# A change to a kernel

A Trainium2 kernel in raw Bass. Each change is traced through the code before it is run; then its result is given, and at the end why.

## The inputs

From the reference program:

~~~python
kernel_name = 'mk_adaln_ffn_d2_seqx_r4_3d198b'
~~~

The reference program's inputs, by name, type and shape:

~~~text
x: float32 [32, 64, 1024]
cond_128: float32 [32, 128]
fside_S_0: float32 [64]
L0_cond_W0: float32 [128, 128]
L0_cond_b0: float32 [128]
L0_cond_W1: float32 [128, 128]
L0_cond_b1: float32 [128]
L0_cond_W2: float32 [128, 8]
L0_cond_b2: float32 [8]
L0_cond_weight: float32 [8, 64, 64, 1]
L0_cond_bias_k: float32 [8, 64]
L0_ffn_weight: float32 [1024, 1024]
L0_ffn_bias: float32 [1024]
L0_ffn_gate_w: float32 [8, 1024]
L0_ffn_in_channel_scale: float32 [8, 1024]
L0_ffn_out_channel_scale: float32 [8, 1024]
L1_cond_weight: float32 [64, 16, 9]
L1_cond_c_weight: float32 [64, 128]
L1_ffn_W: float32 [1024, 1024]
L1_ffn_b: float32 [1024]
L1_ffn_Wq: float32 [256, 1024]
L1_ffn_Wk: float32 [256, 1024]
L1_ffn_A: float32 [8, 16, 1024]
L1_ffn_Bm: float32 [8, 1024, 16]
~~~

## The kernel

This version passes the check below. Parts that the changes do not touch are left out, as marked.

~~~python
from contextlib import ExitStack
import concourse.bass as bass
from concourse import mybir
F32 = mybir.dt.float32
F32R = mybir.dt.float32r
ALU = mybir.AluOpType
ACT = mybir.ActivationFunctionType
AX = mybir.AxisListType
P = 128
B, S, H = 32, 64, 1024
TILES = B * S // P
PAIRS = TILES // 2
L8 = H // P
HALF = 512
E = 8
K8 = 8
R = 16
DK = 32
GROUPS, CG, TAPS = 4, 16, 9
NBG = 2 * GROUPS
# ... lines 21 to 36 stand in the diff
    ctx_row = rows_dram[1:2].rearrange("a b s -> a (b s)")
    ctx = ExitStack()
    with ctx:
        def sb(name, shape, dt=F32):
            return ctx.enter_context(nc.sbuf_tensor(name, shape, dt))
        def sem(name):
            return ctx.enter_context(nc.semaphore(name))
        def sems(name):
            return [sem(f"{name}{p}") for p in range(2)]
        cst = sb("cst", [P, C_END])
        rws = sb("rws", [64, R_END])
# ... lines 48 to 61 stand in the diff
        routing_t = sb("routing_t", [64, P], F32R)
        gate = sb("gate", [P, 64])
        qk = sb("qk", [P, 2, NQK // 2])
        wh = sb("wh", [P, NA])
        wh_t = sb("wh_t", [P, 2, P], F32R)
        hid = sb("hid", [P, 2, B])
        att = sb("att", [B, 64])
        att_t = sb("att_t", [K8, B])
        tok_rows = sb("tok_rows", [B, 2, S])
        signs = late[:, :].rearrange("p (c n) -> p c n", c=L8)
        wlate_s = late[:, :].rearrange("p (a c n) -> p a c n", a=2, c=L8)
        y_t = work[:, 0, :].rearrange("p (c t) -> p c t", c=L8)
        os_sb = work[:, 1, :]
        resid = work[:, 2:4, :]
        mix_w = work[0:K8, :, :].rearrange("k a n -> k (a n)").rearrange("k (o i) -> k o i", o=S)
# ... lines 77 to 82 stand in the diff
        rows_loaded = sem("rows_loaded")
        mix_loaded = sem("mix_loaded")
        scales_loaded = sem("scales_loaded")
        bias0_loaded = sem("bias0_loaded")
        bias1_loaded = sem("bias1_loaded")
        x_loaded = sems("x_loaded")
        aggb_loaded = sems("aggb_loaded")
        ctx_loaded = sems("ctx_loaded")
        stage_loaded = sems("stage_loaded")
        stage_hi = sems("stage_hi")
        stage_lo = sems("stage_lo")
# ... lines 94 to 110 left out
        y_biased = sem("y_biased")
        logits_done = sem("logits_done")
# ... lines 113 to 120 left out
        routing_copied = sem("routing_copied")
        in_scale_done = sem("in_scale_done")
        out_scale_done = sem("out_scale_done")
        u_ready = sem("u_ready")
        u_hi = sem("u_hi")
        u_lo = sem("u_lo")
        ffn0_done = sem("ffn0_done")
        out_scale_ready = sem("out_scale_ready")
        scaled = sem("scaled")
        xb_ready = sem("xb_ready")
        x1_ready = sem("x1_ready")
# ... lines 132 to 139 stand in the diff
        z_lo = sem("z_lo")
        qk_done = sem("qk_done")
        k_copied = sem("k_copied")
        qk_mult = sem("qk_mult")
        scores_ready = sem("scores_ready")
        score_max = sem("score_max")
        score_exp = sem("score_exp")
        score_rcp = sem("score_rcp")
        weights_ready = sem("weights_ready")
        lora_done = sem("lora_done")
        wh_ready = sem("wh_ready")
        wh_turned = sem("wh_turned")
# ... lines 152 to 157 stand in the diff
        resid_loaded = sems("resid_loaded")
        resid_ready = sem("resid_ready")
        out_ready = sem("out_ready")
        out_stored = sems("out_stored")
        block = ctx.enter_context(nc.Block())
        def tile_rows(dram, t):
            return dram[bass.ds(t * P, P), :]
        @block.sync
        def _(sp):
            def load_x(i, p):
                sp.dma_start(xs[:, p, :], tile_rows(x, 2 * i + p)).then_inc(x_loaded[p], 16)
            def load_row(row, i, p, loaded):
                src = row[0:1, bass.ds((2 * i + p) * P, P)]
                sp.dma_start(row_bc[:, p, :], src.broadcast_to([P, P])).then_inc(loaded[p], 16)
            def load_stage(p, src, n):
                sp.dma_start(stage[:, p, 0:n], src).then_inc(stage_loaded[p], 16)
            sp.dma_start(cst[:, :], consts).then_inc(consts_loaded, 16)
            sp.dma_start(rws[:, :], rows).then_inc(rows_loaded, 16)
            sp.dma_start(work[0:K8, :, :].rearrange("k a n -> k (a n)"), mix).then_inc(mix_loaded, 16)
            sp.dma_start(bias_bc[0:64, :], scales).then_inc(scales_loaded, 16)
            load_x(0, 0)
            load_x(0, 1)
            for c in range(2):
                load_stage(c, wsign[:, c, :], H)
            sp.wait_ge(scale_ready, 1)
            sp.dma_start(bias_bc[:, :], bias0.broadcast_to([P, H])).then_inc(bias0_loaded, 16)
            sp.wait_ge(tok_rows_ready, 2)
            sp.dma_start(rows_dram.rearrange("a b s -> b a s"), tok_rows[:, :, :]).then_inc(rows_stored, 16)
            sp.wait_ge(rows_stored, 16)
            load_row(aggb_row, 0, 0, aggb_loaded)
            load_row(aggb_row, 0, 1, aggb_loaded)
# ... lines 189 to 195 stand in the diff
            def step0(i, p):
                both = 4 * i + 2 * p + 2
                sp.wait_ge(xb_ready, both)
                sp.wait_ge(y_biased, both)
                load_x(i + 1, p)
                load_row(aggb_row, i + 1, p, aggb_loaded)
# ... lines 202 to 208 stand in the diff
                sp.wait_ge(stage_lo[0], i + 1)
                load_stage(0, wearly[:, bass.ds(i + 1, 1), :].rearrange("p a n -> p (a n)"), NW)
                step0(i, 1)
            last = PAIRS - 1
            for p in range(2):
                sp.wait_ge(y_biased, 4 * last + 2 * p + 2)
                load_row(ctx_row, 0, p, ctx_loaded)
            def load_raw(i, p):
                sp.wait_ge(x1_stored[p], 16 * (i + 1))
                src = tile_rows(x1_dram, 2 * i + p).rearrange("(n c) (l q) -> l c n q", c=CG, l=L8)
                half = L8 // 2
                for lo in range(2):
                    for l in range(half):
                        part = (lo * half + l) * CG
                        at = 1 - lo
                        sp.dma_start(raw[part:part + CG, p, :, at:at + P],
                                     src[(1 - lo) * half + l]).then_inc(raw_loaded[p], 16)
            sp.wait_ge(pads_zeroed, 2)
            load_raw(0, 0)
# ... lines 228 to 241 stand in the diff
            for p in range(2):
                sp.wait_ge(x1_stored[p], 16 * PAIRS)
                load_resid(0, p)
            def store_out(i, p, both):
                sp.wait_ge(out_ready, both)
                sp.dma_start(tile_rows(out, 2 * i + p), resid[:, p, :]).then_inc(out_stored[p], 16)
# ... lines 248 to 254 stand in the diff
                    store_out(i, p, both)
                    sp.wait_ge(out_stored[p], 16 * (i + 1))
                    load_resid(i + 1, p)
            store_out(last, 0, 4 * last + 2)
            for h in range(2):
                sp.wait_ge(out_ready, 4 * last + 3 + h)
                cols = slice(h * HALF, (h + 1) * HALF)
                sp.dma_start(tile_rows(out, TILES - 1)[:, cols], resid[:, 1, cols]).then_inc(out_stored[1], 16)
# ... lines 263 to 265 left out
        def _(pe):
            mm = nc.tensor.matmul
            pe.wait_ge(consts_loaded, 16)
            mm(bank[0][:, 0:B], cst[:, C_W0:C_W0 + P], cst[:, C_CT:C_CT + B], start=True, stop=True).then_inc(mlp_done, 1)
            mm(bank[1][0:B, 0:S], cst[:, C_CT:C_CT + B], cst[:, C_CW:C_CW + S], start=True, stop=True).then_inc(ctx_done, 1)
            pe.wait_ge(mlp_act, 1)
            mm(bank[0][:, B:2 * B], cst[:, C_W1:C_W1 + P], hid[:, 0, :], start=True, stop=True).then_inc(mlp_done, 1)
            pe.wait_ge(mlp_act, 2)
            mm(bank[2][0:B, 0:K8], hid[:, 1, :], cst[:, C_W2:C_W2 + K8], start=True, stop=True).then_inc(mlp_done, 1)
# ... lines 275 to 278 left out
            mm(bank[0][0:B, 0:S], att_t[:, :], rws[0:K8, R_BK:R_BK + S], start=True, stop=True).then_inc(aggb_done, 1)
            pe.wait_ge(mix_loaded, 16)
            for o in range(S):
                k, at = 4 + o // 16, (o % 16) * B
                if o < S - 1:
                    last = mm(bank[k][:, at:at + B], mix_w[:, o:o + 2, :].rearrange("k o i -> k (o i)"), att_t[:, :],
                              start=True, stop=True)
                else:
                    mm(bank[k][0:64, at:at + B], mix_w[:, o, :], att_t[:, :], start=True, stop=True)
                    last = mm(bank[k][64:128, at:at + B], mix_w[:, 0, :], att_t[:, :], start=True, stop=True)
                if o % 16 == 15:
                    last.then_inc(agg_done, 1)
            def product_y(i, p):
                pe.wait_ge(x_loaded[p], 16 * (i + 1))
                for h in range(2):
                    for c in range(4):
                        at = (4 * h + c) * P
# ... lines 296 to 320 stand in the diff
            def ffn0_step(i, p, k, first_tile=False):
                h, c, a = k // 16, k % 16 // 2, k % 2
                if k in (0, 8):
                    pe.wait_ge(u_hi, 4 * i + 2 * p + 1 + k // 8)
                    pe.wait_ge(u_lo, 4 * i + 2 * p + 1 + k // 8)
                if k % 16 == 0 and not first_tile:
                    pe.wait_ge(scaled, 4 * i + 2 * p - 1 + h)
# ... lines 328 to 363 stand in the diff
                period0(i, 0, i, 1)
# ... lines 365 to 411 stand in the diff
                    pe.wait_ge(late_hi, 4)
# ... lines 413 to 433 stand in the diff
            pe.wait_ge(out_scale_ready, 2 * TILES)
            period1(0, 0, 0, 1, True)
            def gates(i, p):
                pe.wait_ge(qk_mult, 2 * i + p)
                pe.wait_ge(z_biased, 4 * i + 2 * p + 2)
            gates(0, 1)
            period1(0, 1, 1, 0)
            with pe.Fori(1, PAIRS - 1) as i:
                for p in range(2):
                    gates(i, p)
                    pe.wait_ge(out_ready, 4 * i + 2 * p - 2)
                    period1(i, p, i + p, 1 - p)
            gates(last_i, 0)
            pe.wait_ge(out_ready, 4 * last_i - 2)
            period1(last_i, 0, last_i, 1)
            gates(last_i, 1)
            pe.wait_ge(out_ready, 4 * last_i)
            period1(last_i, 1, None, None)
        @block.scalar
        def _(act):
            do = nc.scalar.activation
            for k in range(2):
                act.wait_ge(mlp_done, k + 1)
                do(hid[:, k, :], bank[0][:, k * B:(k + 1) * B], ACT.Gelu,
                   bias=cst[:, C_B0 + k:C_B0 + k + 1]).then_inc(mlp_act, 1)
            act.wait_ge(att_step, 2)
            do(att[:, 16:16 + K8], att[:, 0:K8], ACT.Exp, bias=att[:, 8:9], accum_out=att[:, 9:10]).then_inc(att_exp, 1)
            act.wait_ge(scales_loaded, 16)
            do(scale_w[:, :], bias_bc[0:64, :], ACT.Copy).then_inc(scale_hi, 1)
            def sign_chunk(c):
                p = c % 2
                act.wait_ge(stage_loaded[p], 16 * (c // 2 + 1))
                do(signs[:, c, :], stage[:, p, 0:H], ACT.Sign).then_inc(stage_hi[p], 1)
                if c + 2 < L8:
                    act.wait_ge(stage_hi[p], c // 2 + 1)
                    act.dma_start(stage[:, p, 0:H], wsign[:, c + 2, :]).then_inc(stage_loaded[p], 16)
            for c in range(L8):
                sign_chunk(c)
            def gate_exps(i, p):
                act.wait_ge(gate_max, 2 * i + p + 1)
                do(gate[:, 8:16], bank[2][:, 0:E], ACT.Exp, bias=gate[:, 0:1], accum_out=gate[:, 1:2]).then_inc(gate_exp, 1)
            def copy_routing(i, p):
                act.wait_ge(routing_turned, 2 * i + p + 1)
                do(routing_t[:, :], bank[3][0:64, 0:P], ACT.Copy).then_inc(routing_copied, 1)
            def round_parts(i, p, ready, done, cols, halves=(0, 1)):
                for h in halves:
                    act.wait_ge(ready, 4 * i + 2 * p + h + 1)
                    do(cols(parts[:, p, 0], h), cols(y_t, h), ACT.Copy).then_inc(done, 1)
            by_block = lambda a, h: a[:, 4 * h:4 * h + 4, :]
            by_token = lambda a, h: a[:, :, 64 * h:64 * h + 64]
            def copy_out_scale(i, p, reused):
                for h in range(2):
# ... lines 486 to 488 left out
                    do(os_sb[:, h * HALF:(h + 1) * HALF], bank[6 + h][:, :], ACT.Copy).then_inc(out_scale_ready, 1)
            def round_stage(p, n, loaded, dst):
                act.wait_ge(stage_loaded[p], loaded)
                do(dst, stage[:, p, 0:n], ACT.Copy).then_inc(stage_hi[p], 1)
            def tile0(i, p, reused=True, fresh=False):
                gate_exps(i, p)
                copy_routing(i, p)
                if not fresh:
                    act.wait_ge(ffn0_done, 4 * i + 2 * p - 2)
# ... lines 498 to 526 stand in the diff
                do(gate[:, 16:24], gate[:, 24:32], ACT.Exp, bias=gate[:, 2:3], scale=float(DK) ** -0.5,
                   accum_out=gate[:, 3:4]).then_inc(score_exp, 1)
                if ni is not None:
                    round_parts(ni, q, z_biased, z_hi, by_token, (0,))
                act.wait_ge(wh_turned, 2 * i + p + 1)
# ... lines 532 to 545 stand in the diff
            dve.wait_ge(rows_loaded, 16)
            dve.wait_ge(ctx_done, 1)
            v.tensor_tensor(tok_rows[:, 1, :], bank[1][0:B, 0:S], rws[0:B, R_FS:R_FS + S], ALU.add).then_inc(tok_rows_ready, 1)
            dve.wait_ge(mlp_done, 3)
            v.tensor_tensor(att[:, 0:K8], bank[2][0:B, 0:K8], rws[0:B, R_B2:R_B2 + K8], ALU.add).then_inc(att_step, 1)
            dve.wait_ge(att_step, 1)
            v.tensor_reduce(att[:, 8:9], att[:, 0:K8], AX.X, ALU.max, negate=True).then_inc(att_step, 1)
            dve.wait_ge(att_exp, 1)
# ... lines 554 to 561 left out
            v.tensor_scalar(scale_w[:, :], scale_w[:, :].bitcast(F32), rws[:, R_SG:R_SG + 1], None,
                            ALU.mult).then_inc(scale_signed, 1)
            dve.wait_ge(scale_signed, 1)
            v.scalar_tensor_tensor(scale_w[:, :], bias_bc[0:64, :], rws[:, R_LO:R_LO + 1], scale_w[:, :].bitcast(F32),
# ... lines 566 to 568 left out
            for k in range(4):
                dve.wait_ge(agg_done, k + 1)
                src = bank[4 + k][0:64, :].rearrange("p (o b) -> p b o", b=B)
                v.tensor_copy(agg_bo[0:64, 0::2, 16 * k:16 * k + 16], src[:, 0::2, :]).then_inc(agg_ready, 1)
                src = bank[4 + k][64:128, :].rearrange("p (o b) -> p b o", b=B)
                n = 16 if k < 3 else 15
                ins = v.tensor_copy(agg_bo[64:128, 1::2, 16 * k + 1:16 * k + 1 + n], src[:, 1::2, 0:n])
                if k == 3:
                    ins = v.tensor_copy(agg_bo[64:128, 1::2, 0:1], src[:, 1::2, 15:16])
                ins.then_inc(agg_ready, 1)
            def add_mix_bias(i, p, first_tile=False):
                dve.wait_ge(aggb_loaded[p], 16 * (i + 1))
                if not first_tile:
                    dve.wait_ge(u_lo, 4 * i + 2 * p)
                for h in range(2):
                    dve.wait_ge(y_done, 4 * i + 2 * p + h + 1)
                    v.tensor_tensor(y_t[:, 4 * h:4 * h + 4, :], bank[h][:, :].rearrange("p (c t) -> p c t", c=4),
                                    row_bc[:, p:p + 1, :].broadcast_to([P, 4, P]), ALU.add).then_inc(y_biased, 1)
            def route(i, p):
                t1 = 2 * i + p + 1
                dve.wait_ge(logits_done, t1)
                v.tensor_reduce(gate[:, 0:1], bank[2][:, 0:E], AX.X, ALU.max, negate=True).then_inc(gate_max, 1)
# ... lines 591 to 596 left out
                prob = gate[:, 32:40].rearrange("p (a b e) -> p a b e", a=1, b=1).broadcast_to([P, 2, 2, E])
                v.tensor_copy(routing[:, 0:2, 0:2, :], prob).then_inc(routing_hi, 1)
                dve.wait_ge(routing_hi, t1)
                v.tensor_tensor(routing[:, 0:2, 2:4, :], prob, routing[:, 0:2, 0:2, :].bitcast(F32),
                                ALU.subtract).then_inc(routing_ready, 1)
            def scale_in(i, p):
                for h in range(2):
                    dve.wait_ge(in_scale_done, 4 * i + 2 * p + h + 1)
                    y_h = y_t[:, 4 * h:4 * h + 4, :]
                    v.tensor_tensor(y_h, bank[2 + h][:, :].rearrange("p (c t) -> p c t", c=4), y_h,
                                    ALU.mult).then_inc(u_ready, 1)
            def take_rest(i, p, rounded, done, cols, halves=(0, 1)):
                for h in halves:
                    dve.wait_ge(rounded, 4 * i + 2 * p + h + 1)
                    v.tensor_tensor(cols(parts[:, p, 1], h), cols(y_t, h), cols(parts[:, p, 0], h).bitcast(F32),
                                    ALU.subtract).then_inc(done, 1)
            def scale_out(i, p, h):
                dve.wait_ge(ffn0_done, 4 * i + 2 * p + h + 1)
                dve.wait_ge(out_scale_ready, 4 * i + 2 * p + h + 1)
                o = os_sb[:, h * HALF:(h + 1) * HALF]
                v.tensor_tensor(o, bank[4 + h][:, :], o, ALU.mult).then_inc(scaled, 1)
            by_block = lambda a, h: a[:, 4 * h:4 * h + 4, :]
            by_token = lambda a, h: a[:, :, 64 * h:64 * h + 64]
            def period0(i, p, ni, q, last_y=False):
                add_mix_bias(ni, q)
                if last_y:
                    v.memset(raw[0:64, :, :, 0:1], 0.0).then_inc(pads_zeroed, 1)
                    v.memset(raw[64:128, :, :, P:NB], 0.0).then_inc(pads_zeroed, 1)
                route(ni, q)
                scale_out(i, p, 0)
                scale_in(ni, q)
                take_rest(ni, q, u_hi, u_lo, by_block)
                scale_out(i, p, 1)
            add_mix_bias(0, 0, True)
            route(0, 0)
            scale_in(0, 0)
            take_rest(0, 0, u_hi, u_lo, by_block)
            with dve.Fori(0, PAIRS - 1) as i:
                period0(i, 0, i, 1)
# ... lines 636 to 642 stand in the diff
                for h in halves:
                    dve.wait_ge(conv_done, 4 * i + 2 * p + h + 1)
                    zt = y_t[:, :, 64 * h:64 * h + 64].rearrange("p l (n c) -> p n l c", c=CG)
                    add = row_bc[:, p:p + 1, 64 * h:64 * h + 64].rearrange("p l (n c) -> p n l c", c=CG)
                    v.tensor_tensor(zt, bank[h][:, :].rearrange("p (n l c) -> p n l c", n=4, l=L8),
                                    add.broadcast_to([P, 4, L8, CG]), ALU.add).then_inc(z_biased, 1)
# ... lines 649 to 661 stand in the diff
                t1 = 2 * i + p + 1
                dve.wait_ge(k_copied, t1)
                v.tensor_tensor(qk[:, 1, :], bank[2][:, 0:NQK // 2], qk[:, 0, :], ALU.mult).then_inc(qk_mult, 1)
                dve.wait_ge(qk_mult, t1)
                v.tensor_reduce(gate[:, 24:32], qk[:, 1, :].rearrange("p (e d) -> p e d", e=E), AX.X,
                                ALU.add).then_inc(scores_ready, 1)
                dve.wait_ge(scores_ready, t1)
                v.tensor_reduce(gate[:, 5:6], gate[:, 24:32], AX.X, ALU.max, negate=True).then_inc(score_max, 1)
                dve.wait_ge(score_max, 2 * t1 - 1)
                v.tensor_scalar(gate[:, 2:3], gate[:, 5:6], float(DK) ** -0.5, None, ALU.mult).then_inc(score_max, 1)
                dve.wait_ge(score_exp, t1)
                v.reciprocal(gate[:, 6:7], gate[:, 3:4]).then_inc(score_rcp, 1)
                dve.wait_ge(score_rcp, t1)
                dve.wait_ge(lora_done, t1)
                w = gate[:, 16:24].rearrange("p (e a) -> p e a", a=1).broadcast_to([P, E, R])
                v.scalar_tensor_tensor(wh[:, :].rearrange("p (e r) -> p e r", e=E), w, gate[:, 6:7],
                                       bank[3][:, 0:NA].rearrange("p (e r) -> p e r", e=E),
                                       ALU.mult, ALU.mult).then_inc(wh_ready, 1)
                if ni is not None:
                    add_context(ni, q, (0,))
                dve.wait_ge(wh_hi, t1)
                v.tensor_tensor(wh_t[:, 1, :], bank[3][:, 0:P], wh_t[:, 0, :].bitcast(F32),
                                ALU.subtract).then_inc(wh_lo, 1)
                if ni is not None:
                    take_rest(ni, q, z_hi, z_lo, by_token, (0,))
                    add_context(ni, q, (1,))
                    take_rest(ni, q, z_hi, z_lo, by_token, (1,))
                dve.wait_ge(resid_ready, t1)
                for h in range(2):
                    dve.wait_ge(ffn1_done, 4 * i + 2 * p + h + 1)
                    o = resid[:, p, h * HALF:(h + 1) * HALF]
                    v.tensor_tensor(o, bank[4 + 2 * p + h][:, :], o, ALU.add).then_inc(out_ready, 1)
            with dve.Fori(0, PAIRS - 1) as i:
                period1(i, 0, i, 1)
                period1(i, 1, i + 1, 0)
            period1(last, 0, last, 1)
            period1(last, 1, None, None)
        @block.gpsimd
        def _(pool):
            g = nc.gpsimd
            g.memset(agg, 0.0).then_inc(agg_zeroed, 1)
            def add_bias0(i, p, first_tiles=False):
# ... lines 704 to 706 left out
                g.tensor_tensor(resid[:, p, :], xs[:, p, :], bias_bc[:, :], ALU.add).then_inc(xb_ready, 2)
            def make_x1(i, p):
                pool.wait_ge(xb_ready, 4 * i + 2 * p + 2)
                for h in range(2):
                    pool.wait_ge(scaled, 4 * i + 2 * p + h + 1)
                    cols = slice(h * HALF, (h + 1) * HALF)
                    g.tensor_tensor(resid[:, p, cols], os_sb[:, cols], resid[:, p, cols], ALU.add).then_inc(x1_ready, 1)
            def rest_of_stage(p, n, rounded, dst, hi):
                pool.wait_ge(stage_hi[p], rounded)
                g.tensor_tensor(dst, stage[:, p, 0:n], hi.bitcast(F32), ALU.subtract).then_inc(stage_lo[p], 1)
            pool.wait_ge(agg_done, 4)
# ... lines 718 to 725 stand in the diff
                rest_of_stage(0, NW, i + 5, chunk[1], chunk[0])
                add_bias0(i + 1, 0)
# ... lines 728 to 748 stand in the diff
                g.tensor_tensor(resid[:, p, :], resid[:, p, :], bias_bc[:, :], ALU.add).then_inc(resid_ready, 1)
# ... lines 750 to 759 stand in the diff
    z = lambda *s: np.zeros(s, np.float32)
    perm = lambda w, axis: np.moveaxis(np.moveaxis(w, axis, -1).reshape(*np.moveaxis(w, axis, -1).shape[:-1], P, L8)
                                       .swapaxes(-1, -2).reshape(np.moveaxis(w, axis, -1).shape), -1, axis)
    turned = lambda w: w.reshape(w.shape[0], P, L8).transpose(1, 2, 0)
    consts = z(P, C_END)
    consts[:, C_W0:C_W0 + P] = f["L0_cond_W0"]
    consts[:, C_W1:C_W1 + P] = f["L0_cond_W1"]
    consts[:, C_W2:C_W2 + K8] = f["L0_cond_W2"]
    consts[:, C_CW:C_CW + S] = f["L1_cond_c_weight"].T
    consts[:, C_CT:C_CT + B] = f["cond_128"].T
    consts[:, C_B0] = f["L0_cond_b0"]
    consts[:, C_B1] = f["L0_cond_b1"]
    consts[:, C_GATE:C_GATE + L8 * E] = turned(f["L0_ffn_gate_w"]).reshape(P, L8 * E)
    consts[:, C_ID:C_ID + P] = np.eye(P, dtype=np.float32)
    rows = z(64, R_END)
    rows[0:B, R_B2:R_B2 + K8] = f["L0_cond_b2"]
    rows[0:B, R_FS:R_FS + S] = f["fside_S_0"]
    rows[0:K8, R_BK:R_BK + S] = f["L0_cond_bias_k"]
    is_lo = (np.arange(64) // E) % 2
    rows[:, R_LO] = is_lo
    rows[:, R_SG] = 1 - 2 * is_lo
    mix = f["L0_cond_weight"].reshape(K8, S * S)
    scales = np.concatenate([np.tile(perm(f["L0_ffn_in_channel_scale"], 1), (4, 1)),
                             np.tile(perm(f["L0_ffn_out_channel_scale"], 1), (4, 1))])
    wsign = turned(perm(f["L0_ffn_weight"], 0))
    cw = f["L1_cond_weight"].reshape(GROUPS, CG, CG, TAPS)
    toep = z(2, L8, CG, GROUPS, L8, CG)
    for l in range(L8):
        for k in range(TAPS):
            m = l + k
            toep[m // L8, m % L8, :, :, l, :] = cw[:, :, :, k].transpose(2, 0, 1)
# ... lines 791 to 800 stand in the diff
    import concourse.bacc as bacc
    from concourse.bass_utils import run_bass_kernel_spmd
    nc = bacc.Bacc("TRN2", target_bir_lowering=False, num_devices=1)
    given = lay_out(inputs)
    arrays, args = {}, []
    for name in _INS:
        a = np.ascontiguousarray(given[name])
        arrays[f"in_{name}"] = a
        args.append(nc.dram_tensor(f"in_{name}", a.shape, mybir.dt.from_np(a.dtype), kind="ExternalInput").ap())
    out = nc.dram_tensor("out_tokens", (TILES * P, H), F32, kind="ExternalOutput").ap()
    adaln_ffn_kernel(nc, *args, out)
    r = run_bass_kernel_spmd(nc, [arrays], core_ids=[0])
    got = r.results[0]["out_tokens"]
    return got.reshape(B, S, L8, P).swapaxes(2, 3).reshape(B, S, H)
~~~

## The check

Each version is built for the chip and then run in the instruction-level simulator with its race detector on. The run must end, and the outputs must be finite and agree with the reference within bounds. A version can fail by a data race, a semaphore race, a deadlock, NaN or inf, wrong values, a read of memory that it has not written, or a refusal by the build. The simulator fills memory that was never written with NaN and refuses most reads of bytes that still belong to an earlier tile.

## Change 1, to the kernel above

~~~diff
--- before.py
+++ after.py
@@ -21,16 +21,16 @@
 NB = P + 1
 NQK = 2 * E * DK
 NA = E * R
-NW = NQK + NA + HALF
+NW = NQK + HALF
 C_W0, C_W1, C_W2 = 0, 128, 256
 C_CW, C_CT, C_B0, C_B1 = 264, 328, 360, 361
 C_GATE, C_ID = 362, 426
 C_END = 554
 PRODUCTS = ((0, 0), (0, 1), (1, 0))
-LOGITS_AT, TURN_AT, CONV0_AT = 3, 23, 16
+LOGITS_AT, TURN_AT, SCALES_AT, CONV0_AT = 8, 20, 24, 8
 R_B2, R_FS, R_BK, R_LO, R_SG = 0, 8, 72, 136, 137
 R_END = 138
-def adaln_ffn_kernel(nc, x, consts, rows, mix, wsign, scales, bias0, toep, wearly, wlate, bm, bias1, out):
+def adaln_ffn_kernel(nc, x, consts, rows, mix, wsign, scales, bias0, toep, wearly, wlora, wlate, bm, bias1, out):
     x1_dram = nc.dram_tensor("x1_scratch", (TILES * P, H), F32, kind="Internal").ap()
     rows_dram = nc.dram_tensor("token_rows_scratch", (2, B, S), F32, kind="Internal").ap()
     aggb_row = rows_dram[0:1].rearrange("a b s -> a (b s)")
@@ -48,14 +48,15 @@
         late = sb("late", [P, 2 * L8 * HALF], F32R)
         early = sb("early", [P, 2, L8, NW], F32R)
         lora = sb("lora", [P, 2, H], F32R)
-        band = sb("band", [P, 2, 2 * GROUPS, P], F32R)
+        lora_a = sb("lora_a", [P, L8, NA])
+        band = sb("band", [P, 2 * GROUPS, P])
+        late_raw = sb("late_raw", [P, 2, H])
         stage = sb("stage", [P, 2, NW])
         scale_w = sb("scale_w", [64, H], F32R)
         parts = sb("parts", [P, 2, 2, L8, P], F32R)
         work = sb("work", [P, 4, H])
         xs = sb("xs", [P, 2, H])
         shared = sb("shared", [P, 2 * NBG * NB])
-        taps = sb("taps", [P, 2, NBG, NB], F32R)
         bias_bc = sb("bias_bc", [P, H])
         row_bc = sb("row_bc", [P, 2, P])
         routing = sb("routing", [P, 4, 4, E], F32R)
@@ -77,6 +78,7 @@
         agg = shared[:, 0:B * S]
         agg_bo = agg.rearrange("p (b o) -> p b o", b=B)
         raw = shared[:, :].rearrange("p (a n r) -> p a n r", a=2, n=NBG)
+        late_src = [late_raw[:, 0, :], late_raw[:, 1, :], stage[:, 1, 0:H], xs[:, 0, :]]
         ident = cst[:, C_ID:C_ID + P]
         bank = [ctx.enter_context(nc.psum_tensor(f"bank{k}", [P, HALF], F32)) for k in range(8)]
         consts_loaded = sem("consts_loaded")
@@ -132,8 +134,6 @@
         x1_stored = sems("x1_stored")
         pads_zeroed = sem("pads_zeroed")
         raw_loaded = sems("raw_loaded")
-        taps_hi = sem("taps_hi")
-        taps_lo = sem("taps_lo")
         conv_done = sem("conv_done")
         z_biased = sem("z_biased")
         z_hi = sem("z_hi")
@@ -152,6 +152,8 @@
         wh_hi = sem("wh_hi")
         wh_lo = sem("wh_lo")
         ffn1_done = sem("ffn1_done")
+        band_loaded = sem("band_loaded")
+        lora_a_loaded = sem("lora_a_loaded")
         late_loaded = [sem(f"late_loaded{k}") for k in range(4)]
         late_hi = sem("late_hi")
         late_lo = sem("late_lo")
@@ -189,7 +191,12 @@
             sp.wait_ge(stage_hi[0], 4)
             load_stage(0, wearly[:, 0, :], NW)
             sp.wait_ge(stage_hi[1], 4)
-            load_stage(1, toep, H)
+            load_stage(1, bm, H)
+            sp.dma_start(band[:, :, :].rearrange("p a n -> p (a n)"), toep).then_inc(band_loaded, 16)
+            sp.dma_start(lora_a[:, :, :], wlora).then_inc(lora_a_loaded, 16)
+            late_pairs = wlate.rearrange("q (k c) n -> k q (c n)", c=2)
+            for k in range(2):
+                sp.dma_start(late_raw[:, k, :], late_pairs[k]).then_inc(late_loaded[k], 16)
             def store_x1(i, p, both):
                 sp.wait_ge(x1_ready, both)
                 sp.dma_start(tile_rows(x1_dram, 2 * i + p), resid[:, p, :]).then_inc(x1_stored[p], 16)
@@ -202,7 +209,7 @@
                 store_x1(i, p, both)
             sp.wait_ge(stage_hi[1], 5)
             sp.wait_ge(stage_lo[1], 1)
-            load_stage(1, bm, H)
+            sp.dma_start(stage[:, 1, 0:H], late_pairs[2]).then_inc(late_loaded[2], 16)
             with sp.Fori(0, PAIRS - 1) as i:
                 step0(i, 0)
                 sp.wait_ge(stage_hi[0], i + 5)
@@ -228,14 +235,8 @@
             load_raw(0, 1)
             sp.wait_ge(xb_ready, 2 * TILES)
             sp.dma_start(bias_bc[:, :], bias1.broadcast_to([P, H])).then_inc(bias1_loaded, 16)
+            sp.dma_start(xs[:, 0, :], late_pairs[3]).then_inc(late_loaded[3], 16)
             store_x1(last, 0, 4 * last + 2)
-            pairs = wlate.rearrange("q (k c) n -> k q (c n)", c=2)
-            for k in range(2):
-                sp.dma_start(xs[:, k, :], pairs[k]).then_inc(late_loaded[k], 16)
-            for p in range(2):
-                sp.wait_ge(stage_hi[p], (12, 6)[p])
-                sp.wait_ge(stage_lo[p], (8, 2)[p])
-                sp.dma_start(stage[:, p, 0:H], pairs[2 + p]).then_inc(late_loaded[2 + p], 16)
             store_x1(last, 1, 4 * last + 4)
             def load_resid(i, p):
                 sp.dma_start(resid[:, p, :], tile_rows(x1_dram, 2 * i + p)).then_inc(resid_loaded[p], 16)
@@ -248,7 +249,6 @@
             with sp.Fori(0, PAIRS - 1) as i:
                 for p in range(2):
                     both = 4 * i + 2 * p + 2
-                    sp.wait_ge(taps_lo, both)
                     sp.wait_ge(z_biased, both)
                     load_raw(i + 1, p)
                     load_row(ctx_row, i + 1, p, ctx_loaded)
@@ -296,25 +296,25 @@
                         last = mm(bank[h][:, c * P:(c + 1) * P], xs[:, p, at:at + P],
                                   agg[:, bass.ds((2 * i + p) * P, P)], start=True, stop=True)
                     last.then_inc(y_done, 1)
-            def logits_step(i, p, c):
-                if c % 4 == 0:
-                    pe.wait_ge(y_biased, 4 * i + 2 * p + 1 + c // 4)
-                last = mm(bank[2][:, 0:E], y_t[:, c, :], cst[:, C_GATE + c * E:C_GATE + (c + 1) * E],
-                          start=(c == 0), stop=(c == L8 - 1), skip_group_check=True)
-                if c == L8 - 1:
-                    last.then_inc(logits_done, 1)
+            def product_logits(i, p):
+                for c in range(L8):
+                    if c % 4 == 0:
+                        pe.wait_ge(y_biased, 4 * i + 2 * p + 1 + c // 4)
+                    last = mm(bank[2][:, 0:E], y_t[:, c, :], cst[:, C_GATE + c * E:C_GATE + (c + 1) * E],
+                              start=(c == 0), stop=(c == L8 - 1))
+                last.then_inc(logits_done, 1)
             def turn_routing(i, p):
                 pe.wait_ge(routing_ready, 2 * i + p + 1)
                 nc.tensor.transpose(bank[3][:, 0:P], routing[:, :, :, :].bitcast(F32).rearrange("p a b e -> p (a b e)"),
                                     ident).then_inc(routing_turned, 1)
-            def in_scale_step(i, p, c):
-                if c == 0:
-                    pe.wait_ge(routing_copied, 2 * i + p + 1)
-                last = mm(bank[2 + c // 4][:, c % 4 * P:(c % 4 + 1) * P], scale_w[0:32, c * P:(c + 1) * P],
-                          routing_t[0:32, :], start=True, stop=True, skip_group_check=True)
-                if c % 4 == 3:
+            def product_scales(i, p):
+                pe.wait_ge(routing_copied, 2 * i + p + 1)
+                for h in range(2):
+                    for c in range(4):
+                        at = (4 * h + c) * P
+                        last = mm(bank[2 + h][:, c * P:(c + 1) * P], scale_w[0:32, at:at + P], routing_t[0:32, :],
+                                  start=True, stop=True)
                     last.then_inc(in_scale_done, 1)
-            def product_out_scale():
                 for h in range(2):
                     mm(bank[6 + h][:, :], routing_t[32:64, :], scale_w[32:64, h * HALF:(h + 1) * HALF],
                        start=True, stop=True).then_inc(out_scale_done, 1)
@@ -328,36 +328,29 @@
                 if first_tile and h == 0 and a == 0:
                     pe.wait_ge(stage_hi[c % 2], c // 2 + 1)
                 last = mm(bank[4 + h][:, :], parts[:, p, a, c, :], signs[:, c, h * HALF:(h + 1) * HALF],
-                          start=(k % 16 == 0), stop=(k % 16 == 15), skip_group_check=True)
+                          start=(k % 16 == 0), stop=(k % 16 == 15))
                 if k % 16 == 15:
                     last.then_inc(ffn0_done, 1)
             pe.wait_ge(agg_ready, 8)
             product_y(0, 0)
-            for c in range(L8):
-                logits_step(0, 0, c)
+            product_logits(0, 0)
             pe.wait_ge(scale_ready, 1)
             pe.wait_ge(routing_zeroed, 1)
             turn_routing(0, 0)
-            for c in range(L8):
-                in_scale_step(0, 0, c)
-            product_out_scale()
+            product_scales(0, 0)
             def period0(i, p, ni, q, first_tile=False):
                 pe.wait_ge(y_biased, 4 * i + 2 * p + 2)
                 product_y(ni, q)
                 for k in range(32):
-                    ffn0_step(i, p, k, first_tile)
                     if k == LOGITS_AT:
                         pe.wait_ge(u_ready, 4 * i + 2 * p + 2)
-                    if LOGITS_AT <= k < LOGITS_AT + L8:
-                        logits_step(ni, q, k - LOGITS_AT)
+                        product_logits(ni, q)
                     if k == TURN_AT:
                         turn_routing(ni, q)
-                    if k >= 26:
-                        in_scale_step(ni, q, k - 26)
-                for c in range(6, L8):
-                    in_scale_step(ni, q, c)
-                pe.wait_ge(out_scale_ready, 4 * i + 2 * p + 2)
-                product_out_scale()
+                    if k == SCALES_AT:
+                        pe.wait_ge(out_scale_ready, 4 * i + 2 * p + 2)
+                        product_scales(ni, q)
+                    ffn0_step(i, p, k, first_tile)
             period0(0, 0, 0, 1, True)
             period0(0, 1, 1, 0)
             with pe.Fori(1, PAIRS - 1) as i:
@@ -365,47 +358,38 @@
                 period0(i, 1, i + 1, 0)
             last_i = PAIRS - 1
             period0(last_i, 0, last_i, 1)
-            def conv_step(i, p, j):
-                if j == 0:
-                    pe.wait_ge(taps_hi, 2 * i + p + 1)
-                    pe.wait_ge(taps_lo, 4 * i + 2 * p + 2)
-                n, s, (a, b) = j // 6, j % 6 // 3, PRODUCTS[j % 3]
-                last = mm(bank[n // 4][:, (n % 4) * P:(n % 4 + 1) * P], taps[:, a, n, s:s + P],
-                          band[:, b, s * GROUPS + n % 4, :], start=(j % 6 == 0), stop=(j % 6 == 5), skip_group_check=True)
-                if j % 24 == 23:
-                    last.then_inc(conv_done, 1)
+            def product_conv(i, p):
+                pe.wait_ge(raw_loaded[p], (i + 1) * (16 * L8))
+                for n in range(NBG):
+                    for s in range(2):
+                        last = mm(bank[n // 4][:, (n % 4) * P:(n % 4 + 1) * P], raw[:, p, n, s:s + P],
+                                  band[:, s * GROUPS + n % 4, :], start=(s == 0), stop=(s == 1))
+                    if n % 4 == 3:
+                        last.then_inc(conv_done, 1)
             for k in range(32):
-                ffn0_step(last_i, 1, k)
                 if k == CONV0_AT:
                     pe.wait_ge(y_biased, 2 * TILES)
-                    pe.wait_ge(stage_hi[1], 5)
-                    pe.wait_ge(stage_lo[1], 1)
-                if k >= CONV0_AT:
-                    per = 48 // (32 - CONV0_AT)
-                    for j in range(per * (k - CONV0_AT), per * (k - CONV0_AT + 1)):
-                        conv_step(0, 0, j)
+                    pe.wait_ge(band_loaded, 16)
+                    pe.wait_ge(pads_zeroed, 2)
+                    product_conv(0, 0)
+                ffn0_step(last_i, 1, k)
             def z_step(dst, w, p, k, close=True):
                 c, (a, b) = k // 3, PRODUCTS[k % 3]
-                return mm(dst, parts[:, p, a, c, :], w(b, c), start=(k == 0), stop=(close and k == 23),
-                          skip_group_check=True)
+                return mm(dst, parts[:, p, a, c, :], w(b, c), start=(k == 0), stop=(close and k == 23))
             def period1(i, p, ni, q, late_ready=None):
                 pe.wait_ge(z_hi, 4 * i + 2 * p + 2)
                 pe.wait_ge(z_lo, 4 * i + 2 * p + 2)
                 for k in range(24):
-                    last_qk = z_step(bank[2][:, :], lambda b, c: early[:, b, c, 0:NQK], p, k)
-                    if k == 23:
-                        last_qk.then_inc(qk_done, 1)
-                    last_h = z_step(bank[3][:, 0:NA], lambda b, c: early[:, b, c, NQK:NQK + NA], p, k)
-                    if k == 23:
-                        last_h.then_inc(lora_done, 1)
+                    last = z_step(bank[2][:, :], lambda b, c: early[:, b, c, 0:NQK], p, k)
+                last.then_inc(qk_done, 1)
+                for c in range(L8):
+                    last = mm(bank[3][:, 0:NA], y_t[:, c, :], lora_a[:, c, :], start=(c == 0), stop=(c == L8 - 1))
+                last.then_inc(lora_done, 1)
+                if ni is not None:
+                    product_conv(ni, q)
                 o = [bank[4 + 2 * p], bank[5 + 2 * p]]
-                j = 0
                 for k in range(24):
-                    z_step(o[0][:, :], lambda b, c: early[:, b, c, NQK + NA:NW], p, k, False)
-                    for _ in range(2 if k < 8 else 1):
-                        if ni is not None:
-                            conv_step(ni, q, j)
-                        j += 1
+                    z_step(o[0][:, :], lambda b, c: early[:, b, c, NQK:NW], p, k, False)
                 pe.wait_ge(wh_ready, 2 * i + p + 1)
                 nc.tensor.transpose(bank[3][:, 0:P], wh[:, :], ident).then_inc(wh_turned, 1)
                 if late_ready:
@@ -413,21 +397,18 @@
                     pe.wait_ge(late_lo, 4)
                 for k in range(24):
                     z_step(o[1][:, :], lambda b, c: wlate_s[:, b, c, :], p, k, False)
-                    if j < 48:
-                        if ni is not None:
-                            conv_step(ni, q, j)
-                        j += 1
                 pe.wait_ge(wh_hi, 2 * i + p + 1)
                 pe.wait_ge(wh_lo, 2 * i + p + 1)
                 for h in range(2):
                     for k, (a, b) in enumerate(PRODUCTS):
                         last = mm(o[h][:, :], wh_t[:, a, :], lora[:, b, h * HALF:(h + 1) * HALF],
-                                  start=False, stop=(k == 2), skip_group_check=True)
+                                  start=False, stop=(k == 2))
                     last.then_inc(ffn1_done, 1)
             pe.wait_ge(stage_hi[0], 12)
             pe.wait_ge(stage_lo[0], 8)
-            pe.wait_ge(stage_hi[1], 6)
-            pe.wait_ge(stage_lo[1], 2)
+            pe.wait_ge(stage_hi[1], 5)
+            pe.wait_ge(stage_lo[1], 1)
+            pe.wait_ge(lora_a_loaded, 16)
             pe.wait_ge(z_biased, 2)
             pe.wait_ge(scaled, 2 * TILES)
             pe.wait_ge(u_ready, 2 * TILES)
@@ -498,29 +479,21 @@
                 round_parts(i, p, u_ready, u_hi, by_block)
                 copy_out_scale(i, p, reused)
             tile0(0, 0, False, True)
-            round_stage(1, H, 16 * 5, band[:, 0, :, :].rearrange("p a n -> p (a n)"))
+            round_stage(1, H, 16 * 5, lora[:, 0, :])
             tile0(0, 1, True, True)
             with act.Fori(0, PAIRS - 1) as i:
                 round_stage(0, NW, (i + 5) * 16, early[:, 0, bass.ds(i, 1), :].rearrange("p a n -> p (a n)"))
                 tile0(i + 1, 0)
                 tile0(i + 1, 1)
-            def round_taps(i, p, first=False):
-                act.wait_ge(raw_loaded[p], (i + 1) * (16 * L8))
-                if not first:
-                    act.wait_ge(conv_done, 4 * i + 2 * p)
-                do(taps[:, 0, :, :], raw[:, p, :, :], ACT.Copy).then_inc(taps_hi, 1)
-            round_taps(0, 0, True)
             round_stage(0, NW, 16 * 12, early[:, 0, L8 - 1, :])
-            round_stage(1, H, 16 * 6, lora[:, 0, :])
             act.wait_ge(ffn0_done, 2 * TILES - 2)
             round_parts(0, 0, z_biased, z_hi, by_token)
-            round_taps(0, 1)
             act.wait_ge(ffn0_done, 2 * TILES)
             for k in range(4):
                 act.wait_ge(late_loaded[k], 16)
-                src = xs[:, k, :] if k < 2 else stage[:, k - 2, 0:H]
-                do(wlate_s[:, 0, 2 * k:2 * k + 2, :].rearrange("p c n -> p (c n)"), src, ACT.Copy).then_inc(late_hi, 1)
-            def period1(i, p, ni, q, nni):
+                do(wlate_s[:, 0, 2 * k:2 * k + 2, :].rearrange("p c n -> p (c n)"), late_src[k],
+                   ACT.Copy).then_inc(late_hi, 1)
+            def period1(i, p, ni, q):
                 act.wait_ge(qk_done, 2 * i + p + 1)
                 do(qk[:, 0, :], bank[2][:, NQK // 2:NQK], ACT.Copy).then_inc(k_copied, 1)
                 act.wait_ge(score_max, 4 * i + 2 * p + 2)
@@ -532,14 +505,12 @@
                 do(wh_t[:, 0, :], bank[3][:, 0:P], ACT.Copy).then_inc(wh_hi, 1)
                 if ni is not None:
                     round_parts(ni, q, z_biased, z_hi, by_token, (1,))
-                if nni is not None:
-                    round_taps(nni, p)
             with act.Fori(0, PAIRS - 1) as i:
-                period1(i, 0, i, 1, i + 1)
-                period1(i, 1, i + 1, 0, i + 1)
+                period1(i, 0, i, 1)
+                period1(i, 1, i + 1, 0)
             last = PAIRS - 1
-            period1(last, 0, last, 1, None)
-            period1(last, 1, None, None, None)
+            period1(last, 0, last, 1)
+            period1(last, 1, None, None)
         @block.vector
         def _(dve):
             v = nc.vector
@@ -636,7 +607,6 @@
                 period0(i, 1, i + 1, 0)
             last = PAIRS - 1
             period0(last, 0, last, 1, True)
-            scale_out(last, 1, 0)
             def add_context(i, p, halves=(0, 1)):
                 dve.wait_ge(ctx_loaded[p], 16 * (i + 1))
                 dve.wait_ge(z_lo, 4 * i + 2 * p)
@@ -649,13 +619,13 @@
             dve.wait_ge(u_lo, 2 * TILES)
             add_context(0, 0)
             take_rest(0, 0, z_hi, z_lo, by_token)
+            scale_out(last, 1, 0)
             scale_out(last, 1, 1)
             def rest_of_late(k):
                 dve.wait_ge(late_hi, k + 1)
                 cols = slice(2 * k, 2 * k + 2)
                 hi, lo = (wlate_s[:, a, cols, :].rearrange("p c n -> p (c n)") for a in range(2))
-                src = xs[:, k, :] if k < 2 else stage[:, k - 2, 0:H]
-                v.tensor_tensor(lo, src, hi.bitcast(F32), ALU.subtract).then_inc(late_lo, 1)
+                v.tensor_tensor(lo, late_src[k], hi.bitcast(F32), ALU.subtract).then_inc(late_lo, 1)
             rest_of_late(1)
             rest_of_late(3)
             def period1(i, p, ni, q):
@@ -718,8 +688,7 @@
             pool.wait_ge(bias0_loaded, 16)
             add_bias0(0, 0, True)
             add_bias0(0, 1, True)
-            rest_of_stage(1, H, 5, band[:, 1, :, :].rearrange("p a n -> p (a n)"),
-                          band[:, 0, :, :].rearrange("p a n -> p (a n)"))
+            rest_of_stage(1, H, 5, lora[:, 1, :], lora[:, 0, :])
             with pool.Fori(0, PAIRS - 1) as i:
                 make_x1(i, 0)
                 chunk = [early[:, a, bass.ds(i, 1), :].rearrange("p a n -> p (a n)") for a in range(2)]
@@ -728,21 +697,13 @@
                 make_x1(i, 1)
                 add_bias0(i + 1, 1)
             last = PAIRS - 1
-            def rest_of_taps(i, p):
-                pool.wait_ge(taps_hi, 2 * i + p + 1)
-                g.tensor_tensor(taps[:, 1, :, :], raw[:, p, :, :], taps[:, 0, :, :].bitcast(F32),
-                                ALU.subtract).then_inc(taps_lo, 2)
             make_x1(last, 0)
-            rest_of_taps(0, 0)
             rest_of_stage(0, NW, 12, early[:, 1, L8 - 1, :], early[:, 0, L8 - 1, :])
-            rest_of_stage(1, H, 6, lora[:, 1, :], lora[:, 0, :])
             make_x1(last, 1)
-            rest_of_taps(0, 1)
             for k in (0, 2):
                 pool.wait_ge(late_hi, k + 1)
                 hi, lo = (wlate_s[:, a, 2 * k:2 * k + 2, :].rearrange("p c n -> p (c n)") for a in range(2))
-                src = xs[:, k, :] if k < 2 else stage[:, k - 2, 0:H]
-                g.tensor_tensor(lo, src, hi.bitcast(F32), ALU.subtract).then_inc(late_lo, 1)
+                g.tensor_tensor(lo, late_src[k], hi.bitcast(F32), ALU.subtract).then_inc(late_lo, 1)
             pool.wait_ge(bias1_loaded, 16)
             def add_bias1(i, p):
                 pool.wait_ge(resid_loaded[p], 16 * (i + 1))
@@ -750,10 +711,9 @@
             with pool.Fori(0, PAIRS - 1) as i:
                 for p in range(2):
                     add_bias1(i, p)
-                    rest_of_taps(i + 1, p)
             add_bias1(last, 0)
             add_bias1(last, 1)
-_INS = ["x", "consts", "rows", "mix", "wsign", "scales", "bias0", "toep", "wearly", "wlate", "bm", "bias1"]
+_INS = ["x", "consts", "rows", "mix", "wsign", "scales", "bias0", "toep", "wearly", "wlora", "wlate", "bm", "bias1"]
 def lay_out(a):
     import numpy as np
     f = {k: np.asarray(v) for k, v in a.items()}
@@ -791,10 +751,11 @@
     toep = toep.transpose(1, 2, 0, 3, 4, 5).reshape(P, 2 * GROUPS * P)
     w1 = turned(perm(f["L1_ffn_W"], 0))
     wearly = np.concatenate([turned(f["L1_ffn_Wq"]), turned(f["L1_ffn_Wk"]),
-                             turned(f["L1_ffn_A"].reshape(NA, H)), w1[:, :, 0:HALF]], axis=2)
+                             w1[:, :, 0:HALF]], axis=2)
     bm = perm(f["L1_ffn_Bm"], 1).transpose(0, 2, 1).reshape(NA, H)
     return dict(x=perm(f["x"], 2).reshape(TILES * P, H), consts=consts, rows=rows, mix=mix, wsign=wsign,
                 scales=scales, bias0=perm(f["L0_ffn_bias"], 0)[None], toep=toep, wearly=wearly,
+                wlora=turned(f["L1_ffn_A"].reshape(NA, H)),
                 wlate=w1[:, :, HALF:], bm=bm, bias1=perm(f["L1_ffn_b"], 0)[None])
 def kernel(**inputs):
     import numpy as np
~~~

### Trace

1. Hunks in order.
 - NW 1152 to 1024; LOGITS_AT 8, TURN_AT 20, SCALES_AT 24, CONV0_AT 8; new argument `wlora`.
 - Buffers: `lora_a`, `late_raw` added; `band` becomes F32 and single; `taps` removed; `late_src` list.
 - Semaphores: `taps_hi`, `taps_lo` out; `band_loaded`, `lora_a_loaded` in.
 - SP: `bm` into stage 1; band, lora_a and late_raw loads; late pair 2 into stage 1, pair 3 into `xs[:, 0]`; `taps_lo` wait removed.
 - PE: `skip_group_check` dropped; logits, scales and conv become blocks in banks 0-3, 6, 7; conv and LoRA-A become plain F32.
 - ACT: tap rounding gone; stage 1 goes to `lora`.
 - DVE: `scale_out(last, 1, 0)` moves later; late sources change.
 - Pool: tap remainders gone.
 - Host: `wearly` without A, `wlora` added.

2. Space per partition. Gone: early 8192, stage 1024, band 4096, taps 8256 bytes. New: lora_a 4096, late_raw 8192. Net is 9280 bytes less. `stage[:, p, 0:H]` needs 1024 columns and NW is exactly 1024. Semaphore count is unchanged.

3. Shapes. `turned(A.reshape(NA,H))` is [128, 8, 128], equal to `lora_a`. `toep` is [128, 1024], equal to band's 8*128. `late_pairs[k]` is [128, 1024], as `late_raw[:, k, :]` is. `_INS` and the signature both read toep, wearly, wlora, wlate. wearly is 256+256+512 = 1024 wide, and the slices 0:512 and NQK:NW match.

4. Stage counts. Stage 1: one load plus three ACT loads, then bm makes 5, so `round_stage(1, H, 16 * 5, lora[:, 0, :])` is exact. `stage_hi[1]` ends at 5, `stage_lo[1]` at 1, and PE now waits for 5 and 1 before reading `lora`. Stage 0: 4 + 8 = 12 and 8 remainders, unchanged.

5. Does late pair 2 overwrite bm too early? SP issues it after `stage_hi[1], 5` and `stage_lo[1], 1`, so both readers have finished. Pair 3 into `xs[:, 0]`: readers are pool's add_bias0, covered by `xb_ready` 2*TILES = 32, and PE's product_y of tile 14, covered by the earlier `y_biased` wait of 30. Each pair has its own semaphore, and ACT waits 16 on each before reading. DVE and pool read `late_src[k]` after `late_hi` k+1. `late_raw` has no other writer.

6. The wlate_s writes go over signs. ACT still waits `ffn0_done` 32 first.

7. Period0 for tile t: at k=8 PE waits `u_ready` 2t+2, so banks 2 and 3 are read out before logits write bank 2. The transpose at k=20 writes bank 3 under that same wait. At k=24 `routing_copied` for tile t+1 implies that ACT has read bank 3 and that gate_exps has read bank 2. Banks 6 and 7 are guarded by `out_scale_ready` 2t+2.

8. Can k=24 deadlock? ACT's copy_out_scale(t) stands before gate_exps(t+1), and its lines 486 to 488 are left out. The parameter `reused` points to a wait on the former tile's use of os_sb. Tile t-1's scaling depends on ffn0_done of t-1, finished in the former period. DVE's scale_out(t, 0) comes before scale_in(t+1) and needs only k=15 and out_scale_ready(t); both are reachable. scale_in then gets in_scale_done from k=24. No cycle in the printed lines.

9. An earlier out_scale_done for t+1 could let ACT overwrite os_sb before x1 of t is made. That protection lies in the hidden lines, which the diff leaves alone; the old code issued that product without a `scaled` wait for tile t's second half either. It cannot be decided further here.

10. First trip t=0: logits before step 8 wait u_ready 2; u_ready comes from DVE with in_scale_done of the prologue. product_y(0,1) feeds add_mix_bias for y_biased. Routing follows. Step k=16 skips `scaled` for the first tile. Middle trip t=6: k=0 waits scaled 11, k=16 waits 12, both from period 5.

11. Last layer-0 tile, t=15: at k=8 PE waits y_biased 32, band 16, pads 2, raw_loaded[0] 128. Does SP reach load_raw? It needs y_biased 30 and 32, pads_zeroed 2 and x1_stored[0] 16. DVE gives y_biased 32 and pads_zeroed 2 in period0(last,0) and y_biased 30 one period earlier, and x1_stored[0] 16 comes from SP's own store, all without needing tile 15's FFN. The pads memset follows y_done of tile 15, so PE has finished reading agg, which aliases raw.

12. DVE now runs add_context(0,0) before scale_out(last,1,0). It needs conv_done 2, from PE at k=8. take_rest needs z_hi, where ACT waits ffn0_done 30, tile 14. ACT's tile 15 needs pool's tile 14, and scaled 30 is already given. PE's k=16 waits scaled 30 too. Nothing in this chain needs scaled 31. Pool's make_x1(last,1) merely waits longer.

13. Taps removal: who now guards raw? PE waits `raw_loaded[p], (i + 1) * (16 * L8)`: 128, 256, up to 1024. SP reloads slot p after `z_biased, both`, which follows conv_done of that tile, hence PE's reads. For i=0, p=0 the reload waits z_biased 2. Pads lie outside the DMA columns: at=1 leaves column 0 for partitions 0-63, at=0 leaves column 128 for 64-127. Every element is written before the read.

14. Banks 0 and 1 for conv of t+1: period1(t) starts after z_lo 2t+2, which follows z_biased of t, so DVE has read both. The first conv waits y_biased 32.

15. New read of `y_t` by LoRA-A on PE. Writers are z_biased of tile t, implied by z_lo, and stated by gates. The next writer is add_context(t+1, (0,)): DVE waited `lora_done, t1` and then conv_done. All y_t matmuls precede that increment, and the Trainium skill's tensor-engine page states that matmuls complete in program order. That closes the overwrite. ACT and DVE only read y_t meanwhile.

16. Bank 3 in period1(t): earlier readers are wh_hi and wh_lo of t-1, waited in the former period; for t=0, u_ready 32. The transpose waits wh_ready. Bank 2 is guarded by qk_mult.

17. Does product_conv(t+1) ahead of wh_ready stall? Its raw load is issued at SP's visit for t-1, behind out_ready of t-2, complete by then. ctx_loaded follows likewise. For t=0 raw slot 1 is in the prologue. No cycle.

18. Operands: raw with band, y_t with lora_a are both F32 SBUF pairs, at 4-byte offsets, 128 output columns. The sums are the same, taken at full precision instead of three rounded products.

19. Groups without the skip flag. Do two groups stay open in one bank? Bank 4 is open at k=8 while logits use bank 2; bank 5 is open at k=24 while scales use 2, 3, 6, 7. At most, open o[0] and o[1] coexist with the closed groups of 0, 1, 3. Conv pairs close (s=1) before the next start in the same bank. The final LoRA products continue with start=False and stop at k=2. The Trainium skill's PSUM page warns about `first_mm` clearing a second open group in one bank × quadrant; that does not occur. The group check itself is not described there, so a small doubt stays.

20. Weighing: no fault was reached. Riskiest is PE's new read of y_t, closed by `dve.wait_ge(lora_done, t1)`; next is the reload of raw, closed by `sp.wait_ge(z_biased, both)`. The forecast is that it should pass, with remaining doubt in the group check and the hidden os_sb waits.

Verdict before the run: it passes the check (chance of passing: 87 in 100).

### Result

The version passed the check.

## Why change 1 passed

A near version deadlocked:

~~~text
DeadlockException: Deadlock detected!
simulate(): machine quiescent with 11 timeline(s) still parked — deadlock:
  The program has branches, so an instruction said to be still to come may never run.
  Core 0: ACT is stuck at I-1780 (Activation, kernel.py:493): late_loaded3 (Sem184) is 0 and must be >= 16. Nothing found on this core adds to it.
  Core 0: PE is stuck at I-1022 (Matmult, kernel.py:393): wh_ready (Sem174) is 0 and must be >= 1. DVE I-2088 (TensorScalarPtr, kernel.py:646) would add 1, but comes 11 instructions after I-2062, where DVE is stuck; 3 more instructions would add to it.
[cut]
~~~

From that version to this one:

~~~diff
--- before.py
+++ after.py
@@ -236,4 +236,5 @@
             sp.wait_ge(xb_ready, 2 * TILES)
             sp.dma_start(bias_bc[:, :], bias1.broadcast_to([P, H])).then_inc(bias1_loaded, 16)
+            sp.dma_start(xs[:, 0, :], late_pairs[3]).then_inc(late_loaded[3], 16)
             store_x1(last, 0, 4 * last + 2)
             store_x1(last, 1, 4 * last + 4)
~~~

The easiest line to lose was `sp.dma_start(xs[:, 0, :], late_pairs[3]).then_inc(late_loaded[3], 16)`. The change splits four late loads over three places: two into `late_raw`, one into `stage[:, 1, 0:H]`, and this one into `xs[:, 0, :]`. The ACT loop still runs `act.wait_ge(late_loaded[k], 16)` for k = 0 to 3, so each semaphore needs its own load. Here each has one.

The near version differs only by lacking that line. Its message says `late_loaded3` is 0, must be >= 16, and has nothing adding to it. ACT stops, so `late_hi` ends at 3. DVE's `rest_of_late(3)` waits for `late_hi` 4 and is likely the parked I-2062, since it stands before `period1`. `wh_ready` then stays 0 and PE parks there. The rule comes from code and message: a wait needs increments that add up to its value.

The line's place also matters. It follows `sp.wait_ge(xb_ready, 2 * TILES)`, value 32, so Pool has read `xs`. It follows the earlier `y_biased` wait of 30, so PE's tile 14 product has read slot 0. The value 16 means that the data has landed, as the Trainium skill's DMA page states.

On a chip. No chip run of this version is shown, and a pass in the simulator leaves that open.

The trace in hindsight. The forecast was right. Step 5 decided it: it gave each late pair its own semaphore and found the waits of 32 and 30 that free `xs[:, 0]`. The near run shows how one missing load there stops ACT, DVE and PE. Step 20 ranked the reads of `y_t` and `raw` above this place. The bytes in step 2, the stage counts in step 4 and the waits of 29 and 30 behind steps 10 and 12 recount correctly. Steps 8 and 9 rested on the left-out lines in `copy_out_scale`; step 19 left the group check open. The pass settles those doubts for the checker: the check accepted the groups without the skip flag, and no race or deadlock was reported.

To carry over. When a change splits a loop of loads over several places while a consumer loop still waits on one semaphore per load, list each index with its one issuing line and the waits that free its destination buffer.
